# A change to a kernel

A Trainium2 kernel in raw Bass. Each change is traced through the code before it is run; then its result is given, and at the end why.

## The inputs

From the reference program:

~~~python
kernel_name = 'mk_macaron_d1_jaxref_r8_247ae2'
_drawn_inputs = setup_inputs
def setup_inputs(seed: int=0):
    np.random.seed(seed)
    _w = jnp.asarray
    def _L0_attn_setup():
        import jax, jax.numpy as jnp
        import numpy as np
        N_HEAD = 16
        def _phi(x):
            return jax.nn.silu(x) + 1.0
        key = jax.random.key(seed)
        ks = jax.random.split(key, 8)
        B, T, D = (8, 512, 128)
        s = 0.02
        return {'x': jax.random.normal(ks[0], (B, T, D), jnp.float32), 'Wq': jax.random.normal(ks[1], (D, D), jnp.float32) * s, 'bq': jax.random.normal(ks[2], (D,), jnp.float32) * s, 'Wk': jax.random.normal(ks[3], (D, D), jnp.float32) * s, 'Wv': jax.random.normal(ks[4], (D, D), jnp.float32) * s, 'bv': jax.random.normal(ks[5], (D,), jnp.float32) * s, 'Wo': jax.random.normal(ks[6], (D, D), jnp.float32) * s, 'bo': jax.random.normal(ks[7], (D,), jnp.float32) * s}
    _L0_attn_in = _L0_attn_setup()
    def _L0_ffn_setup():
        import jax, jax.numpy as jnp
        import numpy as np
        B, S, H = (2, 256, 128)
        E_ROUTED = 8
        TOP_K = 2
        I = 256
        key = jax.random.key(seed)
        ks = jax.random.split(key, 9)
        s = 0.02
        return {'x': jax.random.normal(ks[0], (B, S, H), dtype=jnp.float32), 'shared_gate': jax.random.normal(ks[1], (I, H), dtype=jnp.float32) * s, 'shared_up': jax.random.normal(ks[2], (I, H), dtype=jnp.float32) * s, 'shared_down': jax.random.normal(ks[3], (H, I), dtype=jnp.float32) * s, 'gate_w': jax.random.normal(ks[4], (E_ROUTED, H, I), dtype=jnp.float32) * s, 'up_w': jax.random.normal(ks[5], (E_ROUTED, H, I), dtype=jnp.float32) * s, 'down_w': jax.random.normal(ks[6], (E_ROUTED, I, H), dtype=jnp.float32) * s, 'router_w': jax.random.normal(ks[7], (E_ROUTED, H), dtype=jnp.float32) * s, 'routing_bias': jnp.zeros((E_ROUTED,), dtype=jnp.float32)}
    _L0_ffn_in = _L0_ffn_setup()
    _d = {'L0_attn_x': _L0_attn_in['x'], 'L0_attn_Wq': _L0_attn_in['Wq'], 'L0_attn_bq': _L0_attn_in['bq'], 'L0_attn_Wk': _L0_attn_in['Wk'], 'L0_attn_Wv': _L0_attn_in['Wv'], 'L0_attn_bv': _L0_attn_in['bv'], 'L0_attn_Wo': _L0_attn_in['Wo'], 'L0_attn_bo': _L0_attn_in['bo'], 'L0_ffn_shared_gate': _L0_ffn_in['shared_gate'], 'L0_ffn_shared_up': _L0_ffn_in['shared_up'], 'L0_ffn_shared_down': _L0_ffn_in['shared_down'], 'L0_ffn_gate_w': _L0_ffn_in['gate_w'], 'L0_ffn_up_w': _L0_ffn_in['up_w'], 'L0_ffn_down_w': _L0_ffn_in['down_w'], 'L0_ffn_router_w': _L0_ffn_in['router_w'], 'L0_ffn_routing_bias': _L0_ffn_in['routing_bias']}
    _x0 = _d['L0_attn_x']
    _d['L0_attn_x'] = jax.random.normal(jax.random.fold_in(jax.random.key(seed), 1), (32, 256, 128), dtype=_x0.dtype)
    del _x0
    return _d
def setup_inputs(seed=0):
    import zlib
    import numpy as np
    out = dict(_drawn_inputs(seed))
    spreads = {'L0_ffn_routing_bias': (0.0, 0.8)}
    factors = {'L0_attn_bq': 22.833,
     'L0_attn_bo': 8.0,
     'L0_ffn_shared_gate': 8.0,
     'L0_ffn_shared_up': 8.0,
     'L0_ffn_shared_down': 8.0,
     'L0_ffn_gate_w': 8.0,
     'L0_ffn_up_w': 8.0,
     'L0_ffn_down_w': 8.0,
     'L0_ffn_router_w': 8.0}
    for name, (base, spread) in spreads.items():
        noise = np.random.default_rng([zlib.crc32(name.encode()), seed]).standard_normal(out[name].shape)
        drawn = base * np.exp(spread * noise) if base else spread * noise
        out[name] = jnp.asarray(drawn.astype(out[name].dtype))
    for name, factor in factors.items():
        out[name] = (out[name] * factor).astype(out[name].dtype)
    return out
~~~

## The kernel

This version passes the check below. Parts that the changes do not touch are left out, as marked.

~~~python
from contextlib import ExitStack
import concourse.bass as bass
from concourse import mybir
F32 = mybir.dt.float32
F32R = mybir.dt.float32r
BF16 = mybir.dt.bfloat16
I32 = mybir.dt.int32
ALU = mybir.AluOpType
ACT = mybir.ActivationFunctionType
AX_X = mybir.AxisListType.X
P = 128
SUB = 4
TT = P * SUB
JS = 2
ROWS = P * JS
EXPERTS = 9
ROUTED = EXPERTS - 1
PICKS = 2
# ... lines 19 to 24 left out
SCALE = float(HEAD) ** -0.25
Y_RING = 2
# ... lines 27 to 34 left out
BATCHES = (((0,), (1,)) + tuple((t, t + 1) for t in range(2, TILES, 2)),
           tuple((t,) for t in range(TILES)))
MOST = max(len(b) for b in BATCHES[0]) * SUB
BATCH_OF = [[b for b, ts in enumerate(bs) for _ in ts] for bs in BATCHES]
FFN, ATTN = "ffn", "attention"
LAG_T, LAG_G = 1, 2
LEAVE = (15, 8)
# ... lines 42 to 47 stand in the diff
    calls = [[(FFN, 0, t) for t in ts] for ts in ((0,), (1,), (2, 3), (4, 5), (6, 7), (8, 9, 10, 11), (12, 13, 14, 15))]
    groups = [[(ATTN, 1, t) for t in range(t0, t0 + 4)] for t0 in range(0, TILES, 4)]
    calls += [items for items in groups if items[-1][2] < LATE]
    for t in range(TILES):
        calls.append([(FFN, 1, t)])
        calls += [items for items in groups if LATE_TURN.get(items[-1][2]) == t]
# ... lines 54 to 64 left out
NORM_STEPS, POWER_STEPS = 10, 2
POWER_AFTER = 4
STEPS_OF = [POWER_STEPS if items[0][:2] == (FFN, 1) and items[0][2] >= LAG_G else NORM_STEPS for items in NORMS]
# ... lines 68 to 71 left out
PAD_BLOCKS = 2 * ROUTED - 1
# ... lines 73 to 81 left out
FULL_SLOTS, HALF_SLOTS = 65, 6
# ... lines 83 to 86 left out
SLOTS = FULL_SLOTS + len(MIXED_AT)
MIXED_WEIGHTS_AFTER = (17, 20, 25)
FIRST_TABLE = 16
ROWS_TILE, RESULTS_TILE = 10, 12
def wait_count(eng, sem, value):
    if value > 0:
        eng.wait_ge(sem, value)
def macaron(nc, x_in, w_experts, router_wT, routing_bias, w_attn, bq, bv, bo, out):
    tokens = x_in.shape[0]
    tiles = TILES
    assert tokens == tiles * TT
    slots, entries = SLOTS, FULL_SLOTS + HALF_SLOTS
# ... lines 99 to 101 left out
    nobody = PICKS * tokens
# ... lines 103 to 105 left out
    y_rows = nc.dram_tensor("y_rows", (nobody + PAD_BLOCKS * ROWS, P), F32, kind="Internal").ap()
    y_tiles = y_rows[0:nobody].rearrange("(n w p s) d -> n p w (s d)", w=PICKS, p=P, s=SUB)
    with ExitStack() as ctx:
# ... lines 109 to 112 left out
        def sem(name):
            return ctx.enter_context(nc.semaphore(name))
        def ring(n, name, shape, dt=F32):
            return [sb(f"{name}{i}", shape, dt) for i in range(n)]
        def sems(n, name):
            return [sem(f"{name}{i}") for i in range(n)]
        def two(name, shape, dt=F32):
            return ring(2, name, shape, dt)
# ... lines 121 to 142 left out
        before = sb("before", [P, P], BF16)
# ... lines 144 to 158 left out
        rstd = two("rstd", [P, WIDEST])
        shift = two("shift", [P, WIDEST])
# ... lines 161 to 164 left out
        xn = two("xn", [P, SUB, P])
        xT_hi = ring(XT_RING, "xT_hi", [P, TT], F32R)
        xT_lo = ring(XT_RING, "xT_lo", [P, TT], F32R)
        send = ring(SEND_RING, "send", [P, PICKS, SUB, ROW])
        send_to = ring(SEND_TO_RING, "send_to", [P, PICKS, MOST], I32)
# ... lines 170 to 175 stand in the diff
        z = sb("z", [P, MOST, ROUTED])
        score_square = sb("score_square", [P, PICKS, MOST])
        score_nudge = sb("score_nudge", [P, PICKS, MOST])
        score_safe = sb("score_safe", [P, PICKS, MOST])
        score_silu = sb("score_silu", [P, PICKS, MOST])
        score_recip = sb("score_recip", [P, PICKS, MOST])
        first_silu = sb("first_silu", [P, 1])
        prob = sb("prob", [P, PICKS, MOST])
# ... lines 184 to 187 left out
        pick = sb("pick", [P, PICKS, MOST, ROUTED])
        score = sb("score", [P, PICKS, MOST])
# ... lines 190 to 193 left out
        pick_place = sb("pick_place", [P, PICKS, MOST, ROUTED])
# ... lines 195 to 229 left out
        def result_rows(f, s):
            return send_pairs(f, RESULTS_TILE + s % OUT_RING // 4)[:, JS * (s % 4):JS * (s % 4 + 1), 0:P]
        y_to = ring(OUT_RING, "y_to", [P, JS], I32)
        y_in = [y_pair[:, i] for i in range(Y_RING)]
# ... lines 234 to 244 left out
        shared_bank, rank_bank = y_bank
# ... lines 246 to 248 left out
        att_bank = shared_bank
        ranks_at = [rank_bank[:, 0:(MOST + 1) * ROUTED],
                    route_bank[:, 2 * MOST * ROUTED:(3 * MOST + 1) * ROUTED]]
        x_first, x_some, x_rest = sem("x_first"), sem("x_some"), sem("x_rest")
        router_loaded, attn_loaded, down_loaded = sem("router_loaded"), sem("attn_loaded"), sem("down_loaded")
        w_loaded = sems(2, "w_loaded")
        memsets, consts_ready, counted, pad_ready = sem("memsets"), sem("consts_ready"), sem("counted"), sem("pad_ready")
        counting_ready, cleared, pool_cleared = sem("counting_ready"), sem("cleared"), sem("pool_cleared")
        split_hi, split_lo = sem("split_hi"), sem("split_lo")
        bq_ready, ones_ready, bo_ready = sem("bq_ready"), sem("ones_ready"), sem("bo_ready")
        stats_done, norm_step, rstd_done = sem("stats_done"), sem("norm_step"), sem("rstd_done")
        xn_done, send_xn_done = sem("xn_done"), sem("send_xn_done")
        xT_psum, xT_hi_done, xT_lo_done = sem("xT_psum"), sem("xT_hi_done"), sem("xT_lo_done")
        logits_psum, route_step, score_silu_done = sem("logits_psum"), sem("route_step"), sem("score_silu_done")
        ranks_psum, send_copied, filled_reset = sem("ranks_psum"), sem("send_copied"), sem("filled_reset")
        numbers_ready, row_tail_done = sem("numbers_ready"), sem("row_tail_done")
        cells_ready, tables_loaded = sem("cells_ready"), sem("tables_loaded")
# ... lines 266 to 272 stand in the diff
        slot_silu_done, slot_h_done, slot_y_psum = sem("slot_silu_done"), sem("slot_h_done"), sem("slot_y_psum")
        y_to_done, y_out_done = sem("y_to_done"), sem("y_out_done")
# ... lines 275 to 281 stand in the diff
        kv_psum, kv_done, kvo_psum, kvo_done = sem("kv_psum"), sem("kv_done"), sem("kvo_psum"), sem("kvo_done")
        att_psum, x_attended = sem("att_psum"), sem("x_attended")
        stored = sem("stored")
# ... lines 285 to 287 left out
        def x_tile(t):
            return x[:, t, :]
        def x_sub(t, j):
            return x[:, t, j * P:(j + 1) * P]
        def sent_count(f, t):
            n = f * tiles + t
            return (n // SEND_RING + 1) * SUB * PICKS * 16 if n >= 0 else 0
# ... lines 295 to 349 left out
        def pick_places(f):
            loads, adds = [], []
# ... lines 352 to 359 left out
        def first_add(f, t):
            return places[f][1][t]
# ... lines 362 to 367 left out
        def _(sp):
# ... lines 369 to 376 left out
            for t in range(4, tiles):
                sp.dma_start(x[:, t, :].rearrange("p (b n) -> p b n", b=2), x_view[t]).then_inc(x_rest, 16)
            sp.dma_start(attn_raw[:], w_attn).then_inc(attn_loaded, 16)
            sp.dma_start(shared_raw[:], w_experts[0, :, 0:2 * INNER]).then_inc(attn_loaded, 16)
# ... lines 381 to 393 stand in the diff
                    sp.dma_start(table[0:1, first:last], slot_int[first:last, k:k + 1]).then_inc(tables_loaded, 16)
            def load_rows(f, s):
                n = slot_of(f, s)
                most = ROUTED * region + (ROUTED - 2) * ROWS
# ... lines 398 to 403 left out
                else:
# ... lines 405 to 407 left out
                    sp.dma_start(rows[f][n % ROW_RING], x_rows[bass.ds(row, ROWS)].rearrange("(p j) d -> p j d", j=JS)
                                 ).then_inc(rows_loaded[n % ROW_RING], 16)
            def load_mixed_weights(f, m):
# ... lines 411 to 413 left out
                for j, i in enumerate(half_entries(MIXED_AT[m])):
                    e = sp.value_load(w_table[0:1, i:i + 1], min_val=1, max_val=ROUTED)
                    sp.dma_start(mixed_w[q % 2][j][:], w_experts[bass.ds(e, 1), :, 0:2 * INNER].rearrange("e p n -> p (e n)")
# ... lines 417 to 442 stand in the diff
                sp.wait_ge(tables_loaded, tables_count(f, FIRST_SLOTS))
# ... lines 444 to 447 left out
                loads = [t for t in range(tiles) if load_place(f, t) < slots]
                stores = [t for t in range(tiles) if first_add(f, t) + ROW_RING - 1 < slots] if f else []
# ... lines 450 to 453 left out
                for s in range(FIRST_SLOTS, slots):
# ... lines 455 to 458 left out
                    for t in loads:
                        if load_place(f, t) == s:
                            load_picks(f, t)
                    for t in stores:
# ... lines 463 to 469 stand in the diff
                load_picks(1, t)
                while t < tiles - Y_RING and stored_tiles < t:
# ... lines 472 to 477 left out
        def _(pool):
            pool.iota(part(counting_i, 0), [[TT, PICKS], [PICKS * TT, tiles], [1, SUB]], base=0,
# ... lines 480 to 484 left out
            pool.iota(part(counting_i, 5), [[ROWS, PAD_BLOCKS], [1, JS]], base=nobody,
                      channel_multiplier=JS).then_inc(counted, 1)
# ... lines 487 to 505 left out
            pool.memset(pad[:], 0.0).then_inc(pool_cleared, 1)
# ... lines 507 to 516 left out
            def ffn_tile(f, t):
# ... lines 518 to 522 left out
                for w in range(PICKS):
                    for j in range(SUB):
# ... lines 525 to 528 left out
                        if f == 1 and w * SUB + j + 1 == POWER_AFTER and t + LAG_G < tiles:
                            deviation(t + LAG_G)
            def slot_tile(f, s):
                n = slot_of(f, s)
# ... lines 533 to 542 stand in the diff
                for s in range(slots):
                    slot_tile(f, s)
        @block.scalar
        def _(act):
            def split_high(e):
                act.wait_ge(w_loaded[e % 2], (e // 2 + 1) * 16)
                act.activation(w_gu[:, e, 0, :], w_raw[e % 2][:], ACT.Copy).then_inc(split_hi, 1)
            def high(item):
# ... lines 551 to 558 left out
                if item in PLAIN:
                    act.wait_ge(padded, ROUTED * 16)
                    act.activation(plain_xT(item), by_sub(tr_bank[:]), ACT.Copy).then_inc(xT_hi_done, 1)
                else:
                    act.activation(xT_of(item)[0][:], tr_bank[:], ACT.Copy).then_inc(xT_hi_done, 1)
            def normalise(t, subs=range(SUB)):
# ... lines 565 to 569 left out
                for j in subs:
                    bias, scale = norm_of(item, j)
                    last = act.activation(xn[t % 2][:, j, :], x_sub(t, j), ACT.Identity, bias=bias, scale=scale)
# ... lines 573 to 578 left out
            def send_normalised(f, t):
# ... lines 580 to 582 left out
                if f == 1 and t == (RESULTS_TILE - tiles) % SEND_RING:
                    for m in range(slots - OUT_RING, slots):
                        act.wait_ge(y_sent[m % OUT_RING], y_sent_count(m))
                for j in range(SUB):
                    bias, scale = norm_of(item, j)
# ... lines 588 to 593 stand in the diff
                act.activation(send[k][:, 1, :, 0:P], send[k][:, 0, :, 0:P], ACT.Copy).then_inc(send_copied, 1)
            def route_silu(f, b):
# ... lines 596 to 605 left out
            def dispatch():
# ... lines 607 to 621 left out
                send_second(f, 2)
                send_second(f, 3)
# ... lines 624 to 634 stand in the diff
                send_second(f, 4)
                send_second(f, 5)
# ... lines 637 to 640 left out
                for b in range(WRITTEN_OUT, len(BATCHES[f])):
                    ts = BATCHES[f][b]
# ... lines 643 to 645 left out
                    for c in range(HALVES):
                        silu(f * tiles + ts[0], c)
# ... lines 648 to 656 stand in the diff
                        if t == tiles - 3:
                            act.wait_ge(attn_loaded, 80)
                            act.activation(bo_hi[:], bo_rows[:], ACT.Copy).then_inc(bo_ready, 1)
                            act.wait_ge(ones_ready, 1)
                            act.activation(ones_rows[:], ones[0:2, :], ACT.Copy).then_inc(bo_ready, 1)
                    if b + 2 < len(BATCHES[f]):
                        normalise_batch(f, b + 2)
            def slot_weights(f, s):
# ... lines 665 to 670 left out
                act.activation(slot_gu[n % 2][:].rearrange("p a n -> p (a n)"),
                               w_gu[:, bass.ds(e, 1)].rearrange("p e a n -> p (e a n)").bitcast(F32),
                               ACT.Copy).then_inc(slot_gu_done, 1)
            def slot_high(f, s):
# ... lines 675 to 677 left out
                act.activation(xT_hi[n % 2][:, 0:ROWS], slot_tr[n % 2][:, 0:ROWS], ACT.Copy).then_inc(slot_hi_done, 1)
            def mixed_copy(f, s):
# ... lines 680 to 684 left out
                act.activation(mixed_xT, slot_tr[n % 2][:, 0:ROWS], ACT.Copy).then_inc(slot_hi_done, 1)
# ... lines 686 to 692 left out
            def slot_stage(f):
# ... lines 694 to 696 left out
                for s in range(slots):
                    if mixed(s + 1):
                        mixed_copy(f, s + 1)
                    elif s + 1 < slots:
                        slot_high(f, s + 1)
                        slot_weights(f, s + 1)
# ... lines 703 to 708 stand in the diff
                if f == 0:
# ... lines 710 to 715 left out
            def k_silu(t, h_):
# ... lines 717 to 719 left out
                act.activation(phi_k[t % 2][:, 2 * h_:2 * h_ + 2, :],
                               proj_bank(t, h_)[:].rearrange("p (j n) -> p j n", j=2)[:, :, 0:P],
                               ACT.Silu, scale=SCALE).then_inc(k_silu_done, 1)
# ... lines 723 to 726 left out
            def q_silu(t):
# ... lines 728 to 731 left out
                act.activation(phi_q[t % 2][:], proj_bank(t, 2)[:], ACT.Silu, bias=bq_scaled[:, 0:1],
                               scale=SCALE).then_inc(q_silu_done, 1)
# ... lines 734 to 736 left out
            def kvo_out(t):
                act.wait_ge(kvo_psum, t + 1)
                wait_count(act, att_psum, t)
                act.activation(kvo_sb[:].rearrange("p b d -> p (b d)"), kvo_bank, ACT.Copy).then_inc(kvo_done, 1)
            def middle():
                for i in range(TURNS.stop):
                    attn, proj, g, tr = 0 <= i < tiles, 0 <= i + 1 < tiles, 0 <= i - LAG_G < tiles, 0 <= i - LAG_T < tiles
                    if tr:
# ... lines 745 to 750 stand in the diff
                        route_silu(1, i - LAG_G)
                    if g:
                        silu(tiles + i - LAG_G, 0)
# ... lines 754 to 762 left out
                    if g:
                        silu(tiles + i - LAG_G, 1)
# ... lines 765 to 771 left out
            act.activation(router_hi, router_raw[:], ACT.Copy).then_inc(split_hi, 1)
# ... lines 773 to 777 left out
        def _(pe):
# ... lines 779 to 849 left out
            def down_shared(f, t):
                n = f * tiles + t
# ... lines 852 to 858 stand in the diff
                    s = slice(j * P, (j + 1) * P)
                    for c in range(HALVES):
                        last = pe.matmul(shared_bank[:, s], h[t % 2][c][:, s], w_dn[:, 0, c, :], start=(c == 0),
                                         stop=(c == HALVES - 1))
                last.then_inc(shared_psum, 1)
# ... lines 864 to 866 left out
            def dispatch():
# ... lines 868 to 893 left out
                for b in range(WRITTEN_OUT, len(BATCHES[f])):
                    ts = BATCHES[f][b]
# ... lines 896 to 934 left out
            def mixed_gate_up(f, s):
# ... lines 936 to 941 left out
                for bank_, base, signal in ((g_bank[par], 0, slot_g_psum), (u_bank[par], INNER, slot_u_psum)):
                    for c in range(HALVES):
                        for j in range(JS):
                            k = c * ROWS + j * P
# ... lines 946 to 948 left out
            def slot_down(f, s):
# ... lines 950 to 952 left out
                e = [pe.value_load(w_table[0:1, i:i + 1], min_val=1, max_val=ROUTED) for i in picked]
# ... lines 954 to 960 stand in the diff
                                         h[par][0][:, c * ROWS + j * P:c * ROWS + (j + 1) * P],
# ... lines 962 to 964 left out
            def slot_stage(f):
                pe.wait_ge(route_step, routed(f))
                slot_transpose(f, 0)
                for s in range(slots):
                    if s + 1 < slots:
                        slot_transpose(f, s + 1)
                    if f == 0 and s == slots - 1:
# ... lines 972 to 988 left out
            def project(t, h_):
                item = (ATTN, 1, t)
                if t == 0:
                    pe.wait_ge(slot_h_done, slots - 1)
# ... lines 993 to 1019 left out
            def attend(t):
# ... lines 1021 to 1027 stand in the diff
                          bo_parts[:].unsqueeze(1).to_broadcast([2, SUB, P]), start=True, stop=False)
                for j in range(SUB):
# ... lines 1030 to 1032 left out
            def middle():
                for i in range(TURNS.stop):
                    attn, proj, g, tr = 0 <= i < tiles, 0 <= i + 1 < tiles, 0 <= i - LAG_G < tiles, 0 <= i - LAG_T < tiles
                    if i == 0:
                        pe.wait_ge(y_out_done, slots)
# ... lines 1038 to 1043 left out
                    if g:
                        ranks(1, i - LAG_G)
                    if g:
                        gate_up(tiles + i - LAG_G, 0, (i - LAG_G) % XT_RING)
# ... lines 1048 to 1059 left out
                    if g:
                        gate_up(tiles + i - LAG_G, 1, (i - LAG_G) % XT_RING)
                    if 0 <= i - LAG_G - 1 < tiles - 1:
                        down_shared(1, i - LAG_G - 1)
# ... lines 1064 to 1070 left out
        def _(dve):
            stats_made = [0]
            stats_at = {}
            def norm_stats(item):
                kind, f, t = item
                q, i = NORM_OF[item]
                if kind == FFN and f == 0 and t in x_waits:
                    dve.wait_ge(*x_waits[t])
# ... lines 1079 to 1085 stand in the diff
                    dve.wait_ge(norm_step, max([STEPS_BEFORE[r + 1] for r in range(q) if stats_ring(r) == 2], default=1))
                for j in range(0, SUB, 2):
# ... lines 1088 to 1092 left out
            def normaliser(q, first, last):
                n = len(NORMS[q]) * SUB
                rstd_, shift_ = rstd[q % 2][:, 0:n], shift[q % 2][:, 0:n]
                if NORMS[q][0][0] == ATTN:
                    k = NORMS[q][0][2] * SUB
                    rstd_, shift_ = attn_rstd[:, k:k + n], attn_shift[:, k:k + n]
                half, y, yy = half_var[:, 0:n], guess[:, 0:n], square[:, 0:n]
                mean, m2 = stats[stats_ring(q)][:, 0:n, 1], stats[stats_ring(q)][:, 0:n, 2]
                for step in range(first, last):
                    if step > 0:
                        dve.wait_ge(norm_step, STEPS_BEFORE[q] + step)
                    if step == 0:
                        dve.wait_ge(stats_done, max(stats_at[item] for item in NORMS[q]))
                        op = dve.tensor_scalar(half, m2, 0.5 / P, 0.5 * EPS, ALU.mult, ALU.add)
                    if step == 1:
                        op = dve.tensor_scalar(y.bitcast(I32), half.bitcast(I32), -0.5, HALF_RSQRT_MAGIC, ALU.mult, ALU.add)
                    if step == 2:
                        op = dve.tensor_tensor(yy, y, y, ALU.mult)
                    if step in (3, 7):
                        op = dve.tensor_tensor(yy, yy, half, ALU.mult)
                    if step == 4:
                        op = dve.scalar_tensor_tensor(out=yy, in0=yy, scalar=CUBIC, in1=yy, op0=ALU.subtract, op1=ALU.mult)
                    if step == 5:
                        op = dve.scalar_tensor_tensor(out=y, in0=yy, scalar=1.25, in1=y, op0=ALU.add, op1=ALU.mult)
                    if step == 6:
                        op = dve.scalar_tensor_tensor(out=yy, in0=y, scalar=-3.375, in1=y, op0=ALU.mult, op1=ALU.mult)
                    if step == 8:
                        for kind, f, t in NORMS[q - 2] if q > 1 else ():
                            if kind == FFN:
                                dve.wait_ge(send_xn_done, f * tiles + t + 1)
                        op = dve.scalar_tensor_tensor(out=rstd_, in0=yy, scalar=2.25, in1=y, op0=ALU.add, op1=ALU.mult)
                    if step == 9:
                        op = dve.scalar_tensor_tensor(out=shift_, in0=mean, scalar=-1.0, in1=rstd_,
                                                      op0=ALU.mult, op1=ALU.mult)
                    op.then_inc(norm_step, 1)
            def variance(t):
                q = NORM_OF[(FFN, 1, t)][0]
                dve.wait_ge(stats_done, stats_at[(FFN, 1, t)])
                wait_count(dve, rstd_done, t - LAG_G)
                dve.tensor_scalar(var[:], stats[q % 2][:, 0:SUB, 2], 1.0 / P, EPS, ALU.mult, ALU.add).then_inc(norm_step, 1)
            def shift_rows(t):
                q = NORM_OF[(FFN, 1, t)][0]
                dve.wait_ge(rstd_done, t - LAG_G + 1)
# ... lines 1136 to 1140 left out
            def norm(q):
                for item in NORMS[q]:
                    norm_stats(item)
                normaliser(q, 0, NORM_STEPS)
# ... lines 1145 to 1148 left out
            def multiply(n, c):
                dve.wait_ge(silu_done, 2 * n + c + 1)
# ... lines 1151 to 1160 stand in the diff
                                  ALU.subtract).then_inc(split_lo, 1)
            def route(f, b, first, last):
                ts = BATCHES[f][b]
                n = len(ts) * SUB
                base = batch_no(f, b) * ROUTE_STEPS
                one = [P, n, ROUTED]
                both = [P, PICKS, n, ROUTED]
# ... lines 1168 to 1347 left out
            def whole_table(f, first, last):
# ... lines 1349 to 1355 left out
                for k in range(first, last):
# ... lines 1357 to 1446 left out
                    if k == 34:
                        op = dve.scalar_tensor_tensor(out=cell_value[:, 0, singles:end], in0=partly[:, width:more],
                                                      scalar=float(ROWS), in1=region_start, op0=ALU.mult, op1=ALU.add)
                    if k == 35:
                        op = dve.tensor_scalar(cell_value[:, 0, n_cells:n_cells + 1], opened[:, width - 1:width], -float(ROWS),
# ... lines 1452 to 1457 left out
                    if k == 38:
                        op = dve.scalar_tensor_tensor(out=slot_sum[:, 0:1], in0=place_in_list[:], scalar=float(ROWS),
# ... lines 1460 to 1466 left out
                    op.then_inc(table_step, 1)
# ... lines 1468 to 1480 stand in the diff
            def dispatch():
# ... lines 1482 to 1498 left out
                route(f, 2, 0, ROUTE_STEPS)
# ... lines 1500 to 1514 stand in the diff
                    ts = BATCHES[f][b]
# ... lines 1516 to 1519 left out
                    if b > WRITTEN_OUT:
                        multiply_tile(f, ts[0])
                    route(f, b, MASK_STEP, ROUTE_STEPS)
                    row_tails(f, b)
                    if b == WRITTEN_OUT:
                        multiply_tile(f, ts[0])
                    if ts[0] == COUNTED:
# ... lines 1527 to 1530 left out
                    if len(ahead) > 1:
# ... lines 1532 to 1542 stand in the diff
                    for t in ts:
                        if 1 <= t < EXPERTS:
# ... lines 1545 to 1554 left out
            def slot_low(f, s):
# ... lines 1556 to 1559 left out
                dve.tensor_tensor(xT_lo[n % 2][:, 0:ROWS], slot_tr[n % 2][:, 0:ROWS],
                                  xT_hi[n % 2][:, 0:ROWS].bitcast(F32), ALU.subtract).then_inc(slot_lo_done, 1)
# ... lines 1562 to 1568 left out
            def slot_results(f, s):
# ... lines 1570 to 1572 left out
                wait_count(dve, y_sent[k], y_sent_count(n - OUT_RING))
# ... lines 1574 to 1577 left out
                dve.tensor_tensor(result_rows(f, s), y_bank[n % 2][:, 0:ROWS].rearrange("p (j d) -> p j d", j=JS),
                                  row[:, :, WEIGHT:WEIGHT + 1].to_broadcast([P, JS, P]), ALU.mult).then_inc(y_out_done, 1)
            def slot_stage(f):
                slot_low(f, 0)
                for s in range(slots):
                    if s > 1:
                        slot_results(f, s - 2)
                    if s + 1 < slots:
                        slot_low(f, s + 1)
# ... lines 1587 to 1607 stand in the diff
                    value(0, 0)
                slot_results(f, slots - 1)
# ... lines 1610 to 1620 left out
            def normalise_rows(t):
# ... lines 1622 to 1625 left out
                for j in range(SUB):
                    bias, scale = norm_of(item, j)
# ... lines 1628 to 1634 left out
            def add_attention(t):
                dve.wait_ge(att_psum, t + 1)
                dve.tensor_tensor(x_tile(t), att_bank[:], x_tile(t), ALU.add).then_inc(x_attended, 1)
            x_waits = {0: (x_first, 16), 1: (x_some, 48), 4: (x_rest, 16 * (tiles - 4))}
# ... lines 1639 to 1641 left out
            def constants():
# ... lines 1643 to 1646 left out
                dve.tensor_copy(number_weight[:, :, :, 0], part(counting, 0).rearrange("p (w n) -> p w n", w=PICKS)
# ... lines 1648 to 1652 left out
            def padding_constants():
                dve.wait_ge(pool_cleared, 5)
                unused = nobody_numbers.rearrange("p (b j) -> p b j", j=JS)
                dve.tensor_copy(nobody_pad[:, :, :, NUMBER], unused[:, ROUTED:])
                dve.tensor_copy(pad[:, :, :, NUMBER], unused[:, 0:ROUTED]).then_inc(pad_ready, 1)
                dve.memset(passed[:, 0:1], 1.0).then_inc(cells_ready, 1)
                dve.tensor_copy(cell_value[:, 1, :], cell_expert[:, 0:cells + 2 * ROUTED + 1]).then_inc(cells_ready, 1)
            def middle():
                for i in TURNS:
                    attn, proj, g, tr = 0 <= i < tiles, 0 <= i + 1 < tiles, 0 <= i - LAG_G < tiles, 0 <= i - LAG_T < tiles
                    late = [t for t in LATE_TURN if LATE_TURN[t] == i]
                    if attn:
# ... lines 1665 to 1672 stand in the diff
                        if i - LAG_G == tiles - 1:
                            whole_table(1, 0, 1)
                        multiply(tiles + i - LAG_G, 0)
                        if i - LAG_G == tiles - 1:
                            table_piece(1, "last tile")
# ... lines 1678 to 1684 stand in the diff
                        first_table(1, step, min(step + STEPS_A_TURN, FIRST_STEPS))
                    if attn:
                        add_attention(i)
                        norm_stats((FFN, 1, i))
                        if i < LAG_G:
                            normaliser(NORM_OF[(FFN, 1, i)][0], 0, NORM_STEPS)
# ... lines 1691 to 1694 left out
                    if attn and i >= LAG_G:
                        shift_rows(i)
                    for t in late:
                        if t % 4 == 3:
                            normaliser(NORM_OF[(ATTN, 1, t)][0], 0, NORM_STEPS)
                    if g:
# ... lines 1701 to 1708 stand in the diff
            slot_stage(0)
            dve.wait_ge(consts_ready, 3)
# ... lines 1711 to 1719 stand in the diff
    import concourse.bacc as bacc
    from concourse.bass_utils import run_bass_kernel_spmd
# ... lines 1722 to 1742 left out
~~~

## The check

Each version is built for the chip and then run in the instruction-level simulator with its race detector on. The run must end, and the outputs must be finite and agree with the reference within bounds. A version can fail by a data race, a semaphore race, a deadlock, NaN or inf, wrong values, a read of memory that it has not written, or a refusal by the build. The simulator fills memory that was never written with NaN and refuses most reads of bytes that still belong to an earlier tile. The race detector takes semaphore waits and drains, with what follows from them, as order. Queue order serves between TensorE's matmuls and transposes, except in the row-tile case below; on another engine it does not order a compute instruction's write after an earlier compute instruction's read, whatever the distance. It also counts as data races, when nothing orders them, two engines on one PSUM bank and 32-partition quadrant, reads included; two matmuls from different row tiles of one tiling mode into one bank and quadrant; and two Pool instructions in which different Q7 cores both read or both write the same 16 partitions, the cores being counted from each operand's start partition. A wait on an engine's compute instruction covers its earlier compute instructions. Most reads of SBUF or PSUM bytes last written under another tensor's name are refused, padding included.

## Change 1, to the kernel above

~~~diff
--- before.py
+++ after.py
@@ -42,6 +42,7 @@
 ADD_LEAVE, BETWEEN = (12, 8), (3, 2)
 LATE = 8
 BY_VECTOR = (2, 3)
+HALVES_AFTER = {2: (0, 1, 2), 5: (3, 4), 7: (5, 6), 8: (7,)}
 LATE_TURN = {t: t - LATE for t in range(LATE, TILES)}
 TURNS = range(-2, TILES + LAG_G + 1)
 def norm_calls():
@@ -170,6 +171,7 @@
         number_weight = sb("number_weight", [P, PICKS, tiles * SUB, 2])
         pad = sb("pad", [P, ROUTED, JS, ROW])
         y_pair = sb("y_pair", [P, 2, PICKS, TT])
+        shared_half = two("shared_half", [P, TT])
         nobody_pad = y_pair.rearrange("p i w n -> p (i w n)")[:, 0:(PAD_BLOCKS - ROUTED) * JS * ROW].rearrange(
             "p (b j d) -> p b j d", j=JS, d=ROW)
         z_part = sb("z_part", [P, MOST * ROUTED])
@@ -266,7 +268,8 @@
         sent = sems(SEND_RING, "sent")
         table_step, padded, nobody_region = sem("table_step"), sem("padded"), sem("nobody_region")
         gu_psum, silu_done, h_done = sem("gu_psum"), sem("silu_done"), sem("h_done")
-        shared_psum, shared_added = sem("shared_psum"), sem("shared_added")
+        shared_psum, shared_halved = sem("shared_psum"), sem("shared_halved")
+        base_stored, nobody_cleared = sems(2, "base_stored"), sem("nobody_cleared")
         rows_loaded, slot_gu_done = sems(ROW_RING, "rows_loaded"), sem("slot_gu_done")
         slot_xT_psum, slot_hi_done, slot_lo_done = sem("slot_xT_psum"), sem("slot_hi_done"), sem("slot_lo_done")
         slot_g_psum, slot_u_psum = sem("slot_g_psum"), sem("slot_u_psum")
@@ -275,7 +278,7 @@
         mixed_w_loaded, mixed_ready = sems(2, "mixed_w_loaded"), sem("mixed_ready")
         y_sent = sems(OUT_RING, "y_sent")
         y_loaded = sems(Y_RING, "y_loaded")
-        first_added, both_added = sem("first_added"), sem("both_added")
+        picks_added = sem("picks_added")
         proj_psum = sem("proj_psum")
         q_silu_done, k_silu_done, v_done = sem("q_silu_done"), sem("k_silu_done"), sem("v_done")
         phi_q_done, phi_k_done = sem("phi_q_done"), sem("phi_k_done")
@@ -381,13 +384,24 @@
             sp.dma_start(bq_col[:], bq).then_inc(attn_loaded, 16)
             sp.dma_start(bv_b[:], bv.partition_broadcast(P)).then_inc(attn_loaded, 16)
             sp.dma_start(bo_rows[:], bo.partition_broadcast(2)).then_inc(attn_loaded, 16)
+            def store_base(f, t):
+                sp.wait_ge(shared_halved, f * tiles + t + 1)
+                sp.dma_start(y_tiles[t][:, 0, :], x_tile(t)).then_inc(base_stored[t % 2], 16)
+                sp.dma_start(y_tiles[t][:, 1, :], shared_half[t % 2][:]).then_inc(base_stored[t % 2], 16)
             for e in range(1, EXPERTS):
                 wait_count(sp, split_lo, 0 if e == 1 else split_expert(e - 2))
                 sp.dma_start(w_raw[e % 2][:], w_experts[e, :, 0:2 * INNER]).then_inc(w_loaded[e % 2], 16)
-                if e == 2:
+                if e == 3:
                     sp.wait_ge(pad_ready, 1)
                     sp.dma_start(x_rows[ROUTED * region:].rearrange("(b p j) d -> p b (j d)", p=P, j=JS),
                                  nobody_pad.rearrange("p b j d -> p b (j d)")).then_inc(nobody_region, 16)
+                    for b, n in ((0, ROUTED), (ROUTED, PAD_BLOCKS - ROUTED)):
+                        sp.dma_start(y_rows[nobody + b * ROWS:nobody + (b + n) * ROWS].rearrange("(p k) d -> p k d", p=P),
+                                     pad.rearrange("p e j d -> p (e j) d")[:, 0:n * JS, 0:P]).then_inc(nobody_cleared, 16)
+                if e == 2:
+                    sp.wait_ge(x_rest, 16 * (tiles - 4))
+                for t in HALVES_AFTER.get(e, ()):
+                    store_base(0, t)
             def load_tables(f, first, last):
                 sp.wait_ge(table_step, f * TABLE_STEPS + (FIRST_TABLE if first == 0 else TABLE_STEPS))
                 for k, table in enumerate((row_table, w_table)):
@@ -417,26 +431,33 @@
                                  ).then_inc(mixed_w_loaded[q % 2], 16)
             def load_picks(f, t):
                 n = f * tiles + t
-                wait_count(sp, both_added, n - Y_RING + 1)
+                wait_count(sp, picks_added, n - Y_RING + 1)
                 last = slot_of(f, last_slot(f, t))
                 for m in range(last - OUT_RING + 1, last + 1):
                     sp.wait_ge(y_sent[m % OUT_RING], y_sent_count(m))
                 sp.dma_start(y_in[t % Y_RING], y_tiles[t]).then_inc(y_loaded[t % Y_RING], 16)
             def store_tile(t):
-                sp.wait_ge(both_added, tiles + t + 1)
+                sp.wait_ge(picks_added, tiles + t + 1)
                 sp.dma_start(out_view[t], x[:, t, :].rearrange("p (b n) -> p b n", b=2)).then_inc(stored, 16)
             for f in range(2):
+                for t in range(HALVES_AFTER[EXPERTS - 1][-1] + 1 if f == 0 else 0, ROWS_TILE + 2 + (f == 0)):
+                    if f == 1 and t == 1:
+                        load_picks(0, tiles - 1)
+                    store_base(f, t)
                 load_tables(f, 0, FIRST_SLOTS)
                 sp.wait_ge(tables_loaded, tables_count(f, 0))
                 for t in range(ROWS_TILE + 2):
                     sp.wait_ge(sent[ring_of(f, t)], sent_count(f, t))
                 for s in range(ROW_RING):
                     load_rows(f, s)
+                for t in range(ROWS_TILE + 2 + (f == 0), tiles - 1):
+                    store_base(f, t)
                 sp.wait_ge(table_step, f * TABLE_STEPS + FIRST_STEPS + 1)
                 for e in range(ROUTED):
                     end = sp.value_load(pad_table[0:1, e:e + 1], min_val=e * region, max_val=(e + 1) * region - ROWS)
                     sp.dma_start(x_rows[bass.ds(end, ROWS)].rearrange("(p j) d -> p j d", j=JS),
                                  pad[:, e]).then_inc(padded, 16)
+                store_base(f, tiles - 1)
                 for s in range(ROW_RING, FIRST_SLOTS):
                     load_rows(f, s)
                 load_tables(f, FIRST_SLOTS, entries)
@@ -463,7 +484,7 @@
                         if first_add(f, t) + ROW_RING - 1 == s:
                             store_tile(t)
                 if f == 0:
-                    for t in range(len(loads), tiles):
+                    for t in range(len(loads), tiles - 1):
                         load_picks(f, t)
             stored_tiles = len(stores)
             for t in range(len(loads), tiles):
@@ -533,10 +554,14 @@
                 k = n % OUT_RING
                 pool.wait_ge(y_to_done, n + 1)
                 pool.wait_ge(y_out_done, n + 1)
+                if s == 0:
+                    pool.wait_ge(nobody_cleared, 32)
+                    for done in base_stored:
+                        pool.wait_ge(done, (f + 1) * tiles * 16)
                 for j in range(JS):
                     pool.indirect_dma_start(
                         y_rows, bass.IndirectOffsetOnAxis(ap=y_to[k][:, j:j + 1], axis=0),
-                        result_rows(f, s)[:, j, :], None).then_inc(y_sent[k], 16)
+                        result_rows(f, s)[:, j, :], None, compute_op=ALU.add).then_inc(y_sent[k], 16)
             for f in range(2):
                 for t in range(tiles):
                     ffn_tile(f, t)
@@ -588,6 +613,11 @@
                     last = act.activation(send[ring_of(f, t)][:, 0, j, 0:P], x_sub(t, j), ACT.Identity, bias=bias,
                                           scale=scale)
                 last.then_inc(send_xn_done, 1)
+            def shared_to_half(f, t):
+                n = f * tiles + t
+                act.wait_ge(shared_psum, n + 1)
+                wait_count(act, base_stored[t % 2], n // 2 * PICKS * 16)
+                act.activation(shared_half[t % 2][:], shared_bank[:], ACT.Copy, scale=0.5).then_inc(shared_halved, 1)
             def send_second(f, t):
                 k = ring_of(f, t)
                 act.wait_ge(send_xn_done, f * tiles + t + 1)
@@ -624,11 +654,14 @@
                 silu_tile(f, 1)
                 route_silu(f, 2)
                 split_high(1)
+                shared_to_half(f, 0)
                 silu_tile(f, 2)
                 send_normalised(f, 4)
+                shared_to_half(f, 1)
                 high((FFN, f, 4))
                 send_normalised(f, 5)
                 silu_tile(f, 3)
+                shared_to_half(f, 2)
                 send_normalised(f, 6)
                 high((FFN, f, 5))
                 send_normalised(f, 7)
@@ -648,9 +681,11 @@
                     route_silu(f, b)
                     if len(ahead) > 1:
                         high((FFN, f, ahead[1]))
+                    shared_to_half(f, ts[0] - 1)
                     if len(ts) > 1:
                         for c in range(HALVES):
                             silu(f * tiles + ts[1], c)
+                        shared_to_half(f, ts[0])
                     for t in ts:
                         if 1 <= t < EXPERTS:
                             split_high(t)
@@ -703,6 +738,8 @@
                     if f == 0 and s == slots - 1:
                         high((ATTN, 1, 0))
                     slot_silu(f, s)
+                    if s == 0:
+                        shared_to_half(f, tiles - 1)
                     ahead = s - NORMALISE_FROM
                     if f == 0 and 0 <= ahead < 2 * SUB:
                         normalise(ahead // SUB, (ahead % SUB,))
@@ -745,6 +782,8 @@
                         send_normalised(1, i - LAG_T)
                     if i + 2 < tiles:
                         high((ATTN, 1, i + 2))
+                    if 0 <= i - LAG_G - 2 < tiles - 1:
+                        shared_to_half(1, i - LAG_G - 2)
                     if proj:
                         k_silu(i + 1, 0)
                     if g:
@@ -852,7 +891,7 @@
                 if n == 0:
                     pe.wait_ge(down_loaded, 16)
                 pe.wait_ge(h_done, 2 * n + 2)
-                wait_count(pe, shared_added, n)
+                wait_count(pe, shared_halved, n)
                 if f == 1:
                     pe.wait_ge(x_attended, min(t + LAG_G + 2, tiles))
                 for j in range(SUB):
@@ -954,7 +993,7 @@
                 pe.wait_ge(slot_h_done, n + 1)
                 wait_count(pe, y_out_done, n - 1)
                 if s == 0:
-                    pe.wait_ge(shared_added, (f + 1) * tiles)
+                    pe.wait_ge(shared_halved, (f + 1) * tiles)
                 for j in range(JS):
                     for c in range(HALVES):
                         last = pe.matmul(y_bank[par][:, j * P:(j + 1) * P],
@@ -1021,7 +1060,7 @@
                 pe.wait_ge(kvo_done, t + 1)
                 pe.wait_ge(phi_q_done, t + 1)
                 wait_count(pe, x_attended, t)
-                pe.wait_ge(shared_added, tiles + max(0, t - LAG_G - 1))
+                pe.wait_ge(shared_halved, tiles + max(0, t - LAG_G - 1))
                 if t == 0:
                     pe.wait_ge(bo_ready, 5)
                 pe.matmul(att_bank[:].rearrange("p (j d) -> p j d", j=SUB), ones_rows[:],
@@ -1079,7 +1118,7 @@
                 if kind == FFN and f == 1:
                     dve.wait_ge(x_attended, t + 1)
                 if kind == ATTN:
-                    dve.wait_ge(both_added, t + 1)
+                    dve.wait_ge(picks_added, t + 1)
                 if q > 1 and stats_ring(q) < 2:
                     dve.wait_ge(norm_step, STEPS_BEFORE[q - 1])
                 if stats_ring(q) == 2:
@@ -1151,10 +1190,6 @@
                 wait_count(dve, shared_psum, n - 1)
                 dve.tensor_tensor(h[n % 2][c][:], silu_g[c][:], u_bank[gate_bank(n, c)][:],
                                   ALU.mult).then_inc(h_done, 1)
-            def add_shared(f, t):
-                dve.wait_ge(shared_psum, f * tiles + t + 1)
-                dve.scalar_tensor_tensor(out=x_tile(t), in0=shared_bank[:], scalar=0.5, in1=x_tile(t), op0=ALU.mult,
-                                         op1=ALU.add).then_inc(shared_added, 1)
             def split_low(e):
                 dve.wait_ge(split_hi, split_expert(e))
                 dve.tensor_tensor(w_gu[:, e, 1, :], w_raw[e % 2][:], w_gu[:, e, 0, :].bitcast(F32),
@@ -1468,13 +1503,11 @@
             def table_piece(f, k):
                 if k in TABLE_PIECES[f]:
                     whole_table(f, *TABLE_PIECES[f][k])
-            def add_pick(f, t, w):
+            def add_picks(f, t):
                 n = f * tiles + t
-                if w == 0:
-                    dve.wait_ge(y_loaded[t % Y_RING], (n // Y_RING + 1) * 16)
-                else:
-                    dve.wait_ge(first_added, n + 1)
-                dve.tensor_tensor(x_tile(t), y_in[t % Y_RING][:, w, :], x_tile(t), ALU.add).then_inc((first_added, both_added)[w], 1)
+                dve.wait_ge(y_loaded[t % Y_RING], (n // Y_RING + 1) * 16)
+                dve.tensor_tensor(x_tile(t), y_in[t % Y_RING][:, 0, :], y_in[t % Y_RING][:, 1, :], ALU.add
+                                  ).then_inc(picks_added, 1)
             def multiply_tile(f, t):
                 for c in range(HALVES):
                     multiply(f * tiles + t, c)
@@ -1500,15 +1533,12 @@
                 row_tails(f, 2)
                 multiply_tile(f, 1)
                 norm(3)
-                add_shared(f, 0)
                 multiply_tile(f, 2)
                 norm(4)
-                add_shared(f, 1)
                 low((FFN, f, 4))
                 multiply_tile(f, 3)
                 low((FFN, f, 5))
                 padding_constants()
-                add_shared(f, 2)
                 for t in range(1, 4):
                     split_low(t)
                 for b in range(WRITTEN_OUT, len(BATCHES[f])):
@@ -1532,11 +1562,8 @@
                         low((FFN, f, ahead[1]))
                     if b + 2 < len(BATCHES[f]) and NORM_OF[(FFN, f, BATCHES[f][b + 2][0])][1] == 0:
                         norm(NORM_OF[(FFN, f, BATCHES[f][b + 2][0])][0])
-                    if b > 0:
-                        add_shared(f, ts[0] - 1)
                     if len(ts) > 1:
                         multiply_tile(f, ts[1])
-                        add_shared(f, ts[0])
                     if not ahead:
                         table_piece(f, "last tile")
                         table_piece(f, "dispatched")
@@ -1587,21 +1614,17 @@
                     table_piece(f, (s, AHEAD))
                     slot_multiply(f, s)
                     table_piece(f, (s, THEN))
-                    if s == 0:
-                        add_shared(f, tiles - 1)
                     table_piece(f, (s, BEHIND))
                     for t in range(LATE if f == 0 else tiles):
                         if first_add(f, t) == s:
-                            add_pick(f, t, 0)
-                        if first_add(f, t) + 1 == s:
-                            add_pick(f, t, 1)
+                            add_picks(f, t)
                             if f == 0:
                                 norm_stats((ATTN, 1, t))
                         q, i = NORM_OF[(ATTN, 1, t)]
                         if f == 0 and i == len(NORMS[q]) - 1:
+                            if first_add(f, t) + 1 == s:
+                                normaliser(q, 0, NORM_STEPS // 2)
                             if first_add(f, t) + 2 == s:
-                                normaliser(q, 0, NORM_STEPS // 2)
-                            if first_add(f, t) + 3 == s:
                                 normaliser(q, NORM_STEPS // 2, NORM_STEPS)
                 slot_results(f, slots - 2)
                 if f == 0:
@@ -1665,8 +1688,6 @@
                         mask_heads(i)
                     if 0 < i + 1 < tiles:
                         value(i + 1, 0)
-                    for t in late:
-                        add_pick(0, t, 0)
                     if g:
                         route(1, i - LAG_G, RECIP_STEP, ROUTE_STEPS)
                         row_tails(1, i - LAG_G)
@@ -1678,7 +1699,7 @@
                     if 0 < i + 1 < tiles:
                         value(i + 1, 1)
                     for t in late:
-                        add_pick(0, t, 1)
+                        add_picks(0, t)
                         norm_stats((ATTN, 1, t))
                     step = STEPS_A_TURN * (i - COUNTED - LAG_G)
                     if 0 <= step < FIRST_STEPS:
@@ -1701,8 +1722,6 @@
                         multiply(tiles + i - LAG_G, 1)
                     if tr:
                         route(1, i - LAG_T, MASK_STEP, RECIP_STEP)
-                    if 0 <= i - LAG_G - 1 < tiles - 1:
-                        add_shared(1, i - LAG_G - 1)
                     if g and i - LAG_G == tiles - 1:
                         table_piece(1, "dispatched")
             dispatch()
@@ -1711,9 +1730,8 @@
             middle()
             slot_stage(1)
             for t in range(tiles):
-                for w in range(PICKS):
-                    if first_add(1, t) + w >= slots:
-                        add_pick(1, t, w)
+                if first_add(1, t) >= slots:
+                    add_picks(1, t)
 _OUT = ((32, 256, 128), "float32")
 def kernel(**inputs):
     import numpy as np
~~~

### Trace

1. Hunks, in order.
- `HALVES_AFTER` names tiles 0..7 by expert index.
- `shared_half` adds two [128,512] F32 buffers, 4 KiB a partition.
- Semaphores `shared_halved`, `base_stored[2]`, `nobody_cleared` and `picks_added` replace `shared_added`, `first_added` and `both_added`.
- SP gains `store_base`, and the `nobody_region` store moves to `e == 3` with two zeroing DMAs.
- SP places stores around tables and pads, and `load_picks(0, 15)` moves into f=1.
- Pool waits for the bases at `s == 0`, and the scatter gains `compute_op=ALU.add`.
- ACT gains `shared_to_half`, which reads `shared_bank`, in dispatch, slot stage and middle.
- PE waits on `shared_halved` in `down_shared`, `slot_down` and `attend`.
- DVE loses `add_shared`. `add_picks` overwrites x with a sum of two loaded halves, and the attention normaliser moves one slot earlier.

2. Arithmetic. Old: x + 0.5·shared + pick0 + pick1. New: `y_tiles[t][:, 0, :]` gets x, `[:, 1, :]` gets 0.5·shared, scatters add one pick to each, and `add_picks` sums the halves. These are equal. ACT Copy with scale 0.5 from PSUM to SBUF F32 is a legal read. `add_picks` has two SBUF inputs, both starting at partition 0.

3. Is every base stored once? f=0: e=2 gives 0,1,2; e=5 gives 3,4; e=7 gives 5,6; e=8 gives 7; range(8,13) gives 8..12; range(13,15) gives 13,14; then 15. f=1: range(0,12), range(12,15), then 15. Each parity gets 8 tiles × 32 = 256 per f, and Pool waits `(f + 1) * tiles * 16`, 256 then 512. Full coverage.

4. Can `base_stored` waits be met early? ACT waits `n // 2 * 32` before overwriting `shared_half[t % 2]`. For n=5 that is 64, from tiles 1 and 3. For n=18 it is 288, the 256 of f=0 plus tile 0 of f=1. The next store of a parity waits for `shared_halved`, which comes after that ACT wait, so only one tile per parity is in flight. The count requires both of its DMAs in full. No later increment can fill it.

5. f=0 progress on SP. At e=2 the weights are issued first, then SP waits for `shared_halved` 3. ACT reaches tile 2 after `split_high(1)`, whose weights came at e=1. Its `base_stored[0]` wait of 32 comes from tile 0, already issuable. At e=3, `pad_ready` comes from `padding_constants`, before `split_low(1)`, for which SP waits anyway. At e=5, ACT halves 3 and 4 before `split_high(4)`. At e=7, tile 6 needs tiles 0,2,4, stored by e=5. Tile 8 needs tile 6, stored at e=7, before `split_high(8)`.

6. Around the table: tile 14 needs tile 12, stored before `load_tables`, which explains the `+ (f == 0)`. Tile 15 on ACT is after `slot_silu(0)` and needs tile 13, which SP stores after the first rows. Pads are issued before SP waits for tile 15, so an ACT wait on `padded` is served. Lines 868-893 of PE dispatch are left out; the place of `down_shared` against ACT's new order for tile 2 cannot be read there.

7. f=1 progress. ACT turn i halves tile i-4; PE runs `down_shared` of that tile at turn i-1. PE turn i then waits for 16+i-3 halves, tiles up to i-4. At turn 4, ACT needs only 256, already reached. SP: `load_picks(0, 14)` waits for `picks_added` 13, tile 12, DVE turn 4. Then comes `store_base(1, 0)`, and `load_picks(0, 15)` waits for 14, tile 13, turn 5. ACT turn 6 needs tile 0's base; turn 7 needs tile 1's. Tile 15's picks are consumed at turn 7. All are issued by then.

8. End of f=1: tile 14 is halved at turn 18 and needs tile 12's base, which SP issues only after `load_tables` and rows. The table needs the first part of the steps, which DVE issues before `whole_table(1, 0, 1)` at turn 17, and `sent` up to tile 11. Neither needs ACT turn 18. No circle appears.

9. PSUM: `att_bank` is `shared_bank`. `attend(t)` writes after halves up to tile t-4. `down_shared(1, i-3)` writes after `x_attended` i+1. `slot_down(0)` waits for all 16 (32) halves. ACT's reads and DVE's attention reads are therefore each separated from PE's writes.

10. Removed DVE wait: `add_shared(15)` also put PE's read of h[1] before `slot_multiply(1)` rewrote it. What orders that now? ACT waits `shared_psum` in `shared_to_half(f, tiles - 1)` at s=0, then runs `slot_silu` for slot 1, whose result DVE must multiply. Similarly tile 14's half precedes `slot_silu(0)`. The body of `slot_multiply` is left out, but its input is that silu. In dispatch, `multiply` keeps `wait_count(dve, shared_psum, n - 1)`.

11. Does `add_picks` overwrite x while SP's base DMA or ACT still reads it? y_loaded follows `y_sent`, which follows Pool's wait for all bases. ACT's sends precede its last half in its stream, and Pool is behind that. In f=1, `store_base(1, t)` writes `y_tiles[t]`; its `shared_halved` follows `x_attended`, which on DVE follows `add_picks(0, t)` and its y_loaded. So the old load has finished.

12. Are the f=0 x tiles landed before SP reads them? Tiles 0..3 arrive through statistics, normalise, gate-up and `shared_halved`; the rest also through the x_rest wait. All are ordered.

13. Accumulate hazards. The Trainium skill's DMA page says repeated indices in one accumulating scatter lose additions, and an access in between is lost. Real rows have one number per token and pick. Padding numbers come from the iota of `PAD_BLOCKS` × `JS` distinct rows. Target rows are all written first: 8 blocks, then 7, from `pad[..., 0:P]`, zero after `pool_cleared`; shapes [128,16,128] and [128,14,128] match. Pool waits `nobody_cleared` 32. Accumulation is from GpSimd, the permitted queue. f=1 reuse of padding rows follows f=0's `y_sent`.

14. Normaliser order: group 4..7's normaliser waits for counts that include group 0..3's steps. Group 0..3's last steps were issued at first_add(3)+3 and group 4..7's first at first_add(7)+2; now these are first_add(3)+2 and first_add(7)+1, the same gap. The t loop handles 3 before 7. Ends of f=1: `first_add >= slots` covers what the stage skipped.

15. Weighing. No ordering, count or coverage fault is found. What remains unseen is the SBUF total with 4 KiB more, and PE's dispatch order. The riskiest new access is the accumulating scatter onto bases; it is closed by `pool.wait_ge(done, (f + 1) * tiles * 16)` with `nobody_cleared`. The forecast is a pass.

Verdict before the run: it passes the check (chance of passing: 77 in 100).

### Result

The version passed the check. It also gave the right result on a Trainium2 chip.

## Why change 1 passed

A near version failed with a semaphore race:

~~~text
SemaphoreRace: Activation (I-5361) waits for semaphore $152 base_stored >= 32, which can be met by SP (I-82) (incremented it to 16), SP (I-83) (incremented it to 32) and also by SP (I-85) (incremented it to 48), SP (I-86) (incremented it to 64): on hardware the wait may pass after either.
~~~

From that version to this one (the hunks that bear on the fault; one other is left out):

~~~diff
--- before.py
+++ after.py
@@ -270,5 +270,5 @@
         gu_psum, silu_done, h_done = sem("gu_psum"), sem("silu_done"), sem("h_done")
         shared_psum, shared_halved = sem("shared_psum"), sem("shared_halved")
-        base_stored, nobody_cleared = sem("base_stored"), sem("nobody_cleared")
+        base_stored, nobody_cleared = sems(2, "base_stored"), sem("nobody_cleared")
         rows_loaded, slot_gu_done = sems(ROW_RING, "rows_loaded"), sem("slot_gu_done")
         slot_xT_psum, slot_hi_done, slot_lo_done = sem("slot_xT_psum"), sem("slot_hi_done"), sem("slot_lo_done")
@@ -387,6 +387,6 @@
             def store_base(f, t):
                 sp.wait_ge(shared_halved, f * tiles + t + 1)
-                sp.dma_start(y_tiles[t][:, 0, :], x_tile(t)).then_inc(base_stored, 16)
-                sp.dma_start(y_tiles[t][:, 1, :], shared_half[t % 2][:]).then_inc(base_stored, 16)
+                sp.dma_start(y_tiles[t][:, 0, :], x_tile(t)).then_inc(base_stored[t % 2], 16)
+                sp.dma_start(y_tiles[t][:, 1, :], shared_half[t % 2][:]).then_inc(base_stored[t % 2], 16)
             for e in range(1, EXPERTS):
                 wait_count(sp, split_lo, 0 if e == 1 else split_expert(e - 2))
@@ -557,5 +557,6 @@
                 if s == 0:
                     pool.wait_ge(nobody_cleared, 32)
-                    pool.wait_ge(base_stored, (f + 1) * tiles * PICKS * 16)
+                    for done in base_stored:
+                        pool.wait_ge(done, (f + 1) * tiles * 16)
                 for j in range(JS):
                     pool.indirect_dma_start(
@@ -616,5 +617,5 @@
                 n = f * tiles + t
                 act.wait_ge(shared_psum, n + 1)
-                wait_count(act, base_stored, (n - 1) * PICKS * 16)
+                wait_count(act, base_stored[t % 2], n // 2 * PICKS * 16)
                 act.activation(shared_half[t % 2][:], shared_bank[:], ACT.Copy, scale=0.5).then_inc(shared_halved, 1)
             def send_second(f, t):
~~~

The easiest place to break is the reuse of `shared_half`. ACT overwrites `shared_half[t % 2]` while SP may have the stores of two tiles in flight. In the near version every store incremented one `base_stored`, and ACT waited for `(n - 1) * PICKS * 16`, which is 32 at n = 2. The message shows a wait for 32 that I-82 and I-83 can meet, and also I-85 and I-86. These are likely the stores of tiles 0 and 1, with tile 2's half as the waiter.

The deciding rule is in the message and in the Trainium skill's DMA page: when DMAs in flight share a semaphore, later completions can fill the count before the earlier data has landed. Then tile 0's half could be overwritten while it is being read.

Here `base_stored[t % 2]` counts one buffer's stores, and ACT waits for `n // 2 * PICKS * 16`. `store_base` waits for `shared_halved` n + 1, which ACT posts only after that wait. One tile's two DMAs per parity are therefore in flight, and every count asked for is the full total. Pool's `(f + 1) * tiles * 16`, 256 then 512, is a full total as well, reached before accumulation starts.

The chip run of this version was right. The near version on a chip: not run.

The trace in hindsight. The forecast was right. Step 4 decided it: the recounts 64 at n = 5 and 288 at n = 18 hold, and it names the `shared_halved` gate. Step 8's place of the first table steps, step 10's input of `slot_multiply` and step 13's unique row numbers rest on left-out lines. Step 13 also asserts the f=1 reuse of padding rows without quoting a wait. The result settles, for the checker, the SBUF total and the unseen PE dispatch order that step 15 left open.

To carry over. When a change refills a ring of buffers that DMAs read, check that the next DMA on a completion semaphore, most simply one for each buffer, cannot be issued until the wait for the previous full count has passed or the DMAs which that wait counts have completed.
